# A change to a kernel

A Trainium2 kernel in raw Bass. Each change is traced through the code before it is run; then its result is given, and at the end why.

## The inputs

The reference program's inputs, by name, type and shape:

~~~text
x: float32 [32, 32, 512]
cond_512: float32 [32, 64]
L0_cond_weights: float32 [4, 32, 32, 3]
L0_cond_biases: float32 [4, 32]
L0_cond_mod_w: float32 [4, 32, 64]
L0_cond_mod_b: float32 [4, 32]
L0_attn_w_qkv: float32 [1536, 512]
L0_attn_b_qkv: float32 [1536]
L0_attn_w_out: float32 [512, 512]
L0_attn_b_out: float32 [512]
L0_cond2_weights: float32 [4, 32, 32, 3]
L0_cond2_biases: float32 [4, 32]
L0_cond2_mod_w: float32 [4, 32, 64]
L0_cond2_mod_b: float32 [4, 32]
L0_ffn_gate: float32 [8, 16]
L0_ffn_kernel: float32 [512, 512]
L0_ffn_bias: float32 [512]
L0_ffn_lora_A: float32 [16, 32, 512]
L0_ffn_lora_B: float32 [16, 512, 32]
L0_ffn_lora_A_shared: float32 [32, 512]
L0_ffn_lora_B_shared: float32 [512, 32]
~~~

## The kernel

This version passes the check below. Parts that the changes do not touch are left out, as marked.

~~~python
from contextlib import ExitStack
import numpy as np
import concourse.bass as bass
from concourse import mybir
F32 = mybir.dt.float32
F32R = mybir.dt.float32r
ALU = mybir.AluOpType
ACT = mybir.ActivationFunctionType
AX_X = mybir.AxisListType.X
B, C, L = 32, 32, 512
STYLE = 64
TAPS, PH = 3, 4
M = L // PH
MP = M + 2
G, GB = 8, 4
HG = G // 2
NL = 4
TILE_B = (5, 4, 7, 6)
HEADS, HD = 32, 16
NT = L // 128
NQKV = 3 * NT
LORAS, RANK = 16, 32
BANKS = 8
SCALE = 1.0 / float(np.sqrt(C * TAPS ** 2))
EPS = 1e-8
BLUR = [0.125, 0.375, 0.375, 0.125]
BLUR_EDGE = 0.125
QK_SCALE = 1.0 / float(np.sqrt(HD))
C_ALIBI, C_MASK = 0, HEADS * C
C_SEL = C_MASK + 8
N_CONST = C_SEL + C
W_T, W_UP, W_T1, W_T3 = 0, TAPS * NL * C, TAPS * NL * C + TAPS * C, TAPS * NL * C + TAPS * C + PH * C
W_T3B = W_T3 + PH * C
W_CB = W_T3B + PH * C
W_B4, N_W = W_CB + NL, W_CB + NL + C
S_T, S_MB, N_S = NL * PH * C, NL * PH * C + B, NL * PH * C + B + NL
def shape_constants():
    out = np.zeros((128, N_CONST), np.float32)
    slopes = (1.0 / 2.0 ** (np.arange(1, HEADS + 1, dtype=np.float32) * np.float32(8.0 / HEADS))).astype(np.float32)
    k, q = np.arange(C), np.arange(128) % C
    for h in range(HEADS):
        bias = slopes[h] * (k - (C - 1)).astype(np.float32)
        out[:, C_ALIBI + C * h:C_ALIBI + C * h + C] = np.where(q[:, None] >= k[None, :], bias[None, :], np.float32(-1e9))
    for c in range(8):
        out[:, C_MASK + c] = np.arange(128) // HD == c
    out[:, C_SEL:C_SEL + C] = np.tile(np.eye(C), (4, 1))
    return out
def pack_chain(w, b, mw, mb, style):
# ... lines 49 to 51 left out
    out[:, W_T:W_T + TAPS * NL * C] = np.tile(wt.reshape(C, -1), (PH, 1))
    out[:, W_UP:W_UP + TAPS * C] = np.tile(w[1].transpose(0, 2, 1).reshape(C, -1), (PH, 1))
    for at, l, phases in ((W_T1, 0, range(PH)), (W_T3, 2, range(PH)), (W_T3B, 2, TILE_B)):
# ... lines 55 to 58 left out
    out[:, W_CB:W_CB + NL] = np.tile(b.T, (PH, 1))
    out[:, W_B4:W_B4 + C] = b[3][None, :]
    proj[:STYLE, :S_T] = np.tile(mw.transpose(2, 0, 1)[:, :, None, :], (1, 1, PH, 1)).reshape(STYLE, -1)
    proj[:STYLE, S_T:S_MB] = style.T
    proj[:, S_MB:] = np.tile(mb.T, (PH, 1))
    return out, proj
def build(nc, x, xph, chain_w, chain_s, w_qkvT, bqk_d, b_qkv, w_outT, b_out, gates, ffn_w, ffn_b,
          lora_a, lora_bT, lora_asT, lora_bsT, consts, out):
    ctx = ExitStack()
    with ctx:
        def sb(name, shape, dtype=F32):
            return ctx.enter_context(nc.sbuf_tensor(name, shape, dtype))
        def sb_at(name, offset, shape, dtype=F32):
            return nc.alloc_sbuf_tensor_at(name, shape, dtype, offset=offset), offset + 4 * int(np.prod(shape[1:]))
        def sem(name):
            return ctx.enter_context(nc.semaphore(name))
        acc = ctx.enter_context(nc.psum_tensor("acc", [128, BANKS, 512], F32))
        const = sb("const", [128, N_CONST])
        xres = sb("xres", [128, G, L])
        xs = sb("xs", [128, 2, PH, M])
        xp = sb("xp", [128, 2, GB, MP])
        z1a = sb("z1a", [128, 2, GB, M + 1])
        z1b = sb("z1b", [128, 2, GB, M])
# ... lines 82 to 91 left out
        v2 = sb("v2", [128, 2, 2, L])
        S = sb("S", [128, 2, HEADS * C])
# ... lines 94 to 104 left out
        bv_row, bo_row = rows[:, 0, :], rows[:, 1, :]
# ... lines 106 to 116 left out
        taps4 = sb("taps4", [128, 6, C])
        t2 = sb("t2", [128, 2, PH, C])
        t4 = sb("t4", [128, 3, PH, C])
# ... lines 120 to 130 left out
        kff, _ = sb_at("kff", w_at, [128, PH, L])
        kL, at = sb_at("kL", w_at, [128, PH, L], F32R)
        kH, at = sb_at("kH", at, [128, PH, L], F32R)
        aT, at = sb_at("aT", wh_at, [128, PH, G + 1, RANK])
        bT4, at = sb_at("bT4", at, [128, 2, L])
        bT, at = sb_at("bT", at, [64, 2, L])
        axT, at = sb_at("axT", at, [64, 2, 128])
        c2H, at = sb_at("c2H", at, [128, 2, PH * 128], F32R)
        c2L, at = sb_at("c2L", at, [128, 2, PH * 128], F32R)
# ... lines 140 to 148 left out
        scratch = nc.dram_tensor("scratch", (G, 128, PH, M), F32, kind="Internal").ap()
        acc_ready = sem("acc_ready")
        const_in, x_in = sem("const_in"), [sem(f"x_in{i}") for i in range(G)]
        chs_in, chw_in = [sem(f"chs_in{i}") for i in range(2)], [sem(f"chw_in{i}") for i in range(2)]
        wide_in, wqkv_in, wo_in, kff_in, lora_in, gate_in = (
            sem(n) for n in ("wide_in", "wqkv_in", "wo_in", "kff_in", "lora_in", "gate_in"))
        zeros = sem("zeros")
        xs_ready = sem("xs_ready")
        xs_out = [sem(f"xs_out{i}") for i in range(2)]
        xp_in = [sem(f"xp_in{i}") for i in range(2)]
        x_scaled = sem("x_scaled")
        z1b_done, z1_ready = sem("z1b_done"), sem("z1_ready")
        z2_ready, z3_ready = [sem(f"z2_ready{i}") for i in range(2)], [sem(f"z3_ready{i}") for i in range(2)]
        z2_fixed = sem("z2_fixed")
        halo_ready = [sem(f"halo_ready{i}") for i in range(2)]
        ct_ready, q_ready, k_ready, v_ready = (sem(n) for n in ("ct_ready", "q_ready", "k_ready", "v_ready"))
        scored, added, pv_half, cleared = sem("scored"), sem("added"), sem("pv_half"), sem("cleared")
        km_ready = [sem(f"km_ready{t}") for t in range(NT)]
# ... lines 167 to 171 left out
        style_ready, sq_ready, var_read, diag_ready = (sem(n) for n in ("style_ready", "sq_ready", "var_read", "diag_ready"))
        sqrt_ready = sem("sqrt_ready")
        tab_ready, taps_ready, t2_ready, t4_ready, d4_ready = (
            sem(n) for n in ("tab_ready", "taps_ready", "t2_ready", "t4_ready", "d4_ready"))
        w_split, c_split, c2_split, k_split = (sem(n) for n in ("w_split", "c_split", "c2_split", "k_split"))
        bf_in = sem("bf_in")
        lprep = sem("lprep")
        def of(c, names):
            steps = []
            for name in names.split():
                kind, g = name.split(".")
                steps.append((kind, c, int(g)))
            return steps
        order = of(0, "PA.0 PB.0 L1.0 PC.0 L2.0 L2.1 L1.2 L3.0 L2.2 L2.3 L4.0 L4.1 L3.2") + of(1, "PA.0")
        order += of(0, "QK.0 L1.4 V.0 V.1 L4.2 L2.4 L4.3 L2.5 SC.0 L1.6 L3.4 L2.6 SC.1")
        order += of(0, "QK.2 PV.0 V.2 L2.7 OUT.0 L4.4 SC.2 PV.1 V.3 L4.5 OUT.1 L3.6 SC.3")
        order += of(0, "QK.4 PV.2 V.4 L4.6 OUT.2 SC.4 PV.3 V.5 L4.7 OUT.3 SC.5")
        order += of(0, "QK.6") + of(1, "PB.0") + of(0, "PV.4 V.6 OUT.4") + of(1, "PC.0 L1.0") + of(0, "SC.6 PV.5")
        order += of(1, "L2.0") + of(0, "V.7") + of(1, "L2.1 L1.2") + of(0, "OUT.5") + of(1, "L3.0")
        order += of(0, "SC.7") + of(1, "L2.2 L2.3") + of(0, "PV.6") + of(1, "L4.0") + of(0, "OUT.6") + of(1, "L4.1")
        order += of(0, "PV.7") + of(1, "L3.2") + of(0, "OUT.7")
        order += of(1, "LORA.0 LORA.1 L4.2 LORA.2 LORA.3 L4.3 AX.0 L1.4 AX.1 Y.0 AX.2 Y.1 L2.4 L2.5 L1.6 L3.4 AX.3 L2.6 "
                       "Y.2 L2.7 L4.4 Y.3 L4.5 AX.4 L3.6 Y.4 AX.5 L4.6 L4.7 Y.5 AX.6 AX.7 Y.6 Y.7")
        banks_of = {"PA": 1, "PB": 1, "PC": 2, "L1": 2, "L2": 2, "L3": 4, "L4": 1, "LORA": 1, "QK": 4, "V": 1, "SC": 2, "PV": 1,
                    "OUT": 1, "AX": 1, "Y": 1}
        first_use, n = {}, 0
        for step in order:
            first_use[step] = n
            n += banks_of[step[0]]
        exp_after, norm_after, turn_after = {}, {}, {}
        for g in range(G):
            at = order.index(("SC", 0, g))
            exp_after[at + 1] = g
            later = at + {4: 5}.get(g, 4 - g % 2)
            norm_after[later] = g
            turn_after[max(later, order.index(("PV", 0, g - 1)) if g else 0)] = g
        assert len(exp_after) == len(norm_after) == len(turn_after) == G
        def bank(step, i=0):
            return acc[:, (first_use[step] + i) % BANKS, :]
        def take(pe, step, i=0):
            u = first_use[step] + i
            if u >= BANKS:
                reader, value = released[u - BANKS]
                pe.wait_ge(reader, value)
            return bank(step, i)
        def filled(eng, step, i=0):
            eng.wait_ge(acc_ready, first_use[step] + i + 1)
            return bank(step, i)
        def nth(c, g):
            return 8 * c + g + 1
        def by_dve(c, g):
            return (c, g) in [(0, 0), (0, 1), (0, 2), (0, 3), (1, 4), (1, 5), (1, 6), (1, 7)]
        def z1_free(eng, c, g):
            before = nth(c, g) - 3
            if before >= 0:
                eng.wait_ge(acc_ready, first_use[("L2", before // G, before % G)] + 2)
        def halo_free(eng, c, g):
            before = nth(c, g) - 3
            if before >= 0:
                eng.wait_ge(acc_ready, first_use[("L4", before // G, before % G)] + 1)
        def readers(step):
            kind, c, g = step
            return {
                "PA": lambda: [(style_ready, c + 1)],
                "PB": lambda: [(var_read, c + 1)],
                "PC": lambda: [(d4_ready, c + 1), (d4_ready, c + 1)],
                "L1": lambda: [(z1_ready, nth(c, g)), (z1_ready, nth(c, g + 1))],
                "L2": lambda: [(z2_ready[i], nth(c, g)) for i in range(2)],
                "L3": lambda: [(z3_ready[i % 2], nth(c, g + i // 2)) for i in range(4)],
                "L4": lambda: [(ct_ready, nth(c, g))],
                "LORA": lambda: [(lprep, g + 2)],
                "QK": lambda: [(k_ready, g + 1), (k_ready, g + 2), (q_ready, g + 1), (q_ready, g + 2)],
                "V": lambda: [(v_ready, g + 1)],
                "SC": lambda: [(scored, 2 * g + 1), (scored, 2 * g + 2)],
                "PV": lambda: [(oT_ready, g + 1)],
                "OUT": lambda: [(added, g + 1)],
                "AX": lambda: [(ax_ready, g + 1)],
                "Y": lambda: [(y_ready, g + 1)],
            }[kind]()
# ... lines 251 to 254 left out
        def _(sp):
            def input_free(c, g):
                before = nth(c, g) - 3
                if before >= 0:
                    pair = before % G - before % 2
                    sp.wait_ge(acc_ready, first_use[("L1", before // G, pair)] + 2)
            def first_input(g):
                input_free(0, g)
                sp.dma_start(xp[:, g % 2, :, 1:1 + M], xph[g]).then_inc(xp_in[g % 2], 16)
            def second_input(g):
                sp.wait_ge(xs_out[g % 2], 16 * (g // 2 + 1))
                input_free(1, g)
                for p in range(PH):
                    sp.dma_start(xp[32 * p:32 * p + 32, g % 2, :, 1:1 + M],
                                 scratch[g, :, p, :].rearrange("(b c) m -> c b m", b=GB)).then_inc(xp_in[g % 2], 16)
# ... lines 270 to 315 left out
        def _(pe):
            mm = nc.tensor.matmul
            def project_style(step, c):
                a = take(pe, step)
                pe.wait_ge(chs_in[c], 16)
                for l in range(NL):
                    last = mm(a[:, B * l:B * l + B], mwT[:, l, :], styT, start=True, stop=True)
                last.then_inc(acc_ready, 1)
            def sum_squares(step, c):
                a = take(pe, step)
                pe.wait_ge(sq_ready, c + 1)
                for l in range(NL):
                    last = mm(a[:, B * l:B * l + B], w2sum[:, l].rearrange("p a b -> p (a b)"), sq[:, l, :],
                              start=True, stop=True)
                last.then_inc(acc_ready, 1)
            def demod_rows(step, c):
                pe.wait_ge(diag_ready, c + 1)
                if c == 0:
                    pe.wait_ge(zeros, 2)
                for i in range(2):
                    a = take(pe, step, i)
                    mm(a, scale32[:, :], d4diag[:, i],
                       start=True, stop=True).then_inc(acc_ready, 1)
# ... lines 339 to 346 left out
                def before(i):
                    return mm(a[i][0:32, :], wT[96:128, 2, 0, :], xp[96:128, (g + i) % 2, :, 0:M], start=False,
                              stop=False, tile_position=(96, 0), skip_group_check=True)
                def after(i):
                    return mm(a[i][96:128, :], wT[0:32, 0, 0, :], xp[0:32, (g + i) % 2, :, 2:2 + M], start=False,
                              stop=True, tile_position=(0, 96), skip_group_check=True)
# ... lines 353 to 356 left out
            def layer2(step, c, g):
                a, b = take(pe, step, 0), take(pe, step, 1)
                pe.wait_ge(z1_ready, nth(c, g))
                for i, (out_, src) in enumerate(((a, z1a[:, g % 2, :, 0:M]), (b, z1b[:, g % 2]))):
                    mm(out_, t2[:, i].rearrange("p a b -> p (a b)"), src, start=True, stop=True).then_inc(acc_ready, 1)
# ... lines 362 to 369 left out
                def edge_product(i, tile, src, dst, tap, shift):
                    return mm(a[i][tile][dst:dst + 32, :], wT[src:src + 32, tap, 2, :],
                              z[i][1 - tile][src:src + 32, :, shift:shift + M], start=False, stop=shift == 1,
                              tile_position=(src, dst), skip_group_check=True)
                def before_0(i):
                    return edge_product(i, 0, 64, 0, 2, 0)
                def after_7(i):
                    return edge_product(i, 1, 0, 64, 0, 2)
                def after_3(i):
                    return edge_product(i, 0, 32, 96, 0, 1)
                def before_4(i):
                    return edge_product(i, 1, 96, 32, 2, 1)
# ... lines 382 to 389 left out
            def layer4(step, c, g):
                a = take(pe, step)
                for tile in range(2):
                    pe.wait_ge(halo_ready[tile], nth(c, g))
                for b in range(GB):
                    o = a[:, 128 * b:128 * b + 128]
                    for i, z in enumerate((z3[:, 0, g % 2, b, 1:1 + M], z3[:, 1, g % 2, b, 1:1 + M], halo[:, g % 2, b, :])):
                        last = mm(o, z, t4[:, i].rearrange("p a b -> p (a b)"), start=i == 0, stop=i == 2)
                last.then_inc(acc_ready, 1)
            def lora(step, i):
                a = take(pe, step)
                if i == 0:
                    pe.wait_ge(lora_in, 16 * 5)
                    pe.wait_ge(lprep, 1)
                if i < 2:
                    for half in range(2):
                        for t in range(4):
                            lhs = la_nat[:, t, :].rearrange("p (m s) -> p s m", s=PH)[:, 2 * i + half, :]
                            last = mm(a[:, 256 * half:256 * half + 256], lhs, gmat[:, t].rearrange("p g r -> p (g r)"),
                                      start=t == 0, stop=t == 3)
                else:
                    h = i - 2
                    for t in range(4):
                        last = mm(a, gmat[:, t, 4 * h:4 * h + 4, :].rearrange("p g r -> p (g r)"), lbT[:, t, :], start=t == 0, stop=t == 3)
                last.then_inc(acc_ready, 1)
            def split_products(out, moving, stationary, first=True):
                high, low = 0, 1
                n = 0
                for s in range(PH):
                    for x, y in ((high, high), (high, low), (low, high)):
                        last = mm(out, stationary[x][:, s], moving[y][:, s], start=first and n == 0,
                                  stop=n == 3 * PH - 1, skip_group_check=not first)
                        n += 1
                return last
            def keys_queries(step, g):
                if g == 0:
                    pe.wait_ge(w_split, PH)
                pe.wait_ge(c_split, g + 2)
                at = g % HG
                tokens = [z[:, at:at + 2].rearrange("p g s n -> p s g n") for z in (cH, cL)]
                for i in range(4):
                    a = take(pe, step, i)
                    for t in range(2):
                        col = (NT * (1 - i // 2) + 2 * (i % 2) + t) * 128
                        last = split_products(a[:, 256 * t:256 * t + 256], tokens,
                                              (wH[:, :, col:col + 128], wL[:, :, col:col + 128]))
                    last.then_inc(acc_ready, 1)
            def values_of_tokens(step, g):
                a = take(pe, step)
                split_products(a, (wH[:, :, 2 * L:3 * L], wL[:, :, 2 * L:3 * L]),
                               (cH[:, g % HG], cL[:, g % HG])).then_inc(acc_ready, 1)
            def scores(step, g):
                a = [take(pe, step, 0), take(pe, step, 1)]
                pe.wait_ge(q_ready, g - g % 2 + 2)
                for t in range(NT):
                    pe.wait_ge(km_ready[t], g + 1)
                    for b in range(GB):
                        last = mm(a[t // 2][32 * b:32 * b + 32, 256 * (t % 2):256 * (t % 2) + 256],
                                  qT[:, t, g % 2, 32 * b:32 * b + 32], km[:, t, :, 32 * b:32 * b + 32],
                                  start=True, stop=True, tile_position=(0, 32 * b))
                    if t % 2:
                        last.then_inc(acc_ready, 1)
# ... lines 452 to 465 left out
            def output(step, g):
                a = take(pe, step)
                if g == 0:
                    pe.wait_ge(wo_in, 16)
                pe.wait_ge(oT_ready, g + 1)
                for t in range(NT):
                    last = mm(a, oT[:, g % 2, 128 * t:128 * t + 128], woT[:, t, :], start=t == 0, stop=t == NT - 1)
                last.then_inc(acc_ready, 1)
            def low_rank(step, g):
                a = take(pe, step)
                if g == 0:
                    pe.wait_ge(lprep, 5)
                pe.wait_ge(ct_ready, nth(1, g))
                for s in range(PH):
                    for i, gi in enumerate((g, G)):
                        last = mm(a[32 * i:32 * i + 32, 0:128], aT[:, s, gi, :], cT[:, g % HG, s, :], start=s == 0, stop=s == 3,
                                  tile_position=(0, 32 * i))
                last.then_inc(acc_ready, 1)
            def feed_forward(step, g):
                a = take(pe, step)
                pe.wait_ge(ax_ready, g + 1)
                pe.wait_ge(bt_ready, g + 1)
                mm(a, axT[0:64, g % 2, :], bT[0:64, g % 2, :], start=True, stop=False, skip_group_check=True)
                if g == 0:
                    pe.wait_ge(k_split, 1)
                pe.wait_ge(c2_split, g + 1)
                parts = [z[:, g % 2].rearrange("p (s n) -> p s n", s=PH) for z in (c2H, c2L)]
                split_products(a, (kH, kL), parts, first=False).then_inc(acc_ready, 1)
            for step in order:
# ... lines 495 to 512 left out
                elif kind == "L4":
                    if g == 0:
                        pe.wait_ge(t4_ready, c + 1)
                    layer4(step, c, g)
                elif kind == "LORA":
# ... lines 518 to 533 left out
        def _(act):
            def scaled(dst, step, i, c, g, layer, pad=1):
                a = filled(act, step, i)
                for b in range(GB):
                    at = GB * g + b
                    last = nc.scalar.activation(dst[:, b, pad:pad + M], a[:, M * b:M * b + M], ACT.Identity,
                                                bias=tabB[:, layer, at:at + 1], scale=tabA[:, layer, at:at + 1])
                return last
            def exponentials(g):
                act.wait_ge(shifted, g + 1)
                nc.scalar.activation(S[:, g % 2, :], S[:, g % 2, :], ACT.Exp).then_inc(exp_done, 1)
            def input_to_z1(step, c, g):
                for i in range(2):
                    z1_free(act, c, g + i)
                    scaled(z1b[:, (g + i) % 2], step, i, c, g + i, 0, pad=0).then_inc(z1b_done, 1)
            nc.scalar.dma_start(chw[:, :], chain_w[0]).then_inc(chw_in[0], 16)
            for n, step in enumerate(order):
                kind, c, g = step
                if kind == "PB":
                    act.wait_ge(var_read, c + 1)
                    nc.scalar.activation(dv[:, 1].rearrange("p a b -> p (a b)"), dv[:, 0].rearrange("p a b -> p (a b)"),
                                         ACT.Sqrt).then_inc(sqrt_ready, 1)
                elif kind == "L1":
                    if g == 0:
                        act.wait_ge(tab_ready, c + 1)
                    input_to_z1(step, c, g)
                elif kind == "L2":
                    for i in range(1 if by_dve(c, g) else 2):
                        scaled(z2[:, i, g % 2], step, i, c, g, 1).then_inc(z2_ready[i], 1)
                elif kind == "L3":
                    for g2 in (g, g + 1):
                        for tile in range(1 if by_dve(c, g) else 2):
                            z = z3[:, tile, g2 % 2]
                            scaled(z, step, 2 * (g2 - g) + tile, c, g2, 2).then_inc(z3_ready[tile], 1)
                            act.wait_ge(z3_ready[tile], nth(c, g2))
                            halo_free(act, c, g2)
                            rows_ = slice(64 * tile, 64 * tile + 64)
                            at = 0 if tile else 2
                            nc.scalar.activation(halo[rows_, g2 % 2], z[rows_, :, at:at + M],
                                                 ACT.Copy).then_inc(halo_ready[tile], 1)
                elif kind == "PV":
                    a = filled(act, step)
                    nc.scalar.activation(oT[:, g % 2, :], a, ACT.Copy).then_inc(oT_ready, 1)
                elif kind == "AX":
                    a = filled(act, step)
                    nc.scalar.activation(axT[0:64, g % 2, :], a[0:64, 0:128], ACT.Copy).then_inc(ax_ready, 1)
                    if g >= 2:
                        act.wait_ge(acc_ready, first_use[("Y", 1, g - 2)] + 1)
                    if g == 0:
                        act.wait_ge(lprep, 5)
                    q = 32 * (g % 4)
                    nc.scalar.activation(bT[0:32, g % 2, :], bT4[q:q + 32, g // 4, :], ACT.Copy).then_inc(bt_ready, 1)
                if n in exp_after:
                    exponentials(exp_after[n])
        @block.gpsimd
        def _(pool):
            tt = nc.gpsimd.tensor_tensor
            steps = [0]
            def after(ins):
                steps[0] += 1
                ins.then_inc(pool_done, 1)
                pool.wait_ge(pool_done, steps[0])
            def masked_keys(g):
                mask = const[:, C_MASK:C_MASK + 8].unsqueeze(2).broadcast_to((128, 8, 128))
                if g >= 1:
                    pool.wait_ge(acc_ready, first_use[("SC", 0, g - 1)] + 2)
                for t in range(NT):
                    pool.wait_ge(k_ready, g - g % 2 + t // 2 + 1)
                    tt(km[:, t], kT[:, t, g % 2, :].unsqueeze(1).broadcast_to((128, 8, 128)), mask,
                       ALU.mult).then_inc(km_ready[t], 1)
                    pool.wait_ge(km_ready[t], g + 1)
            after(nc.gpsimd.memset(z1a[96:128, :, :, 0], 0.0))
            after(nc.gpsimd.memset(z1a[0:32, :, :, M], 0.0))
# ... lines 607 to 612 left out
            last.then_inc(zeros, 1)
            pool.wait_ge(zeros, 1)
            nc.gpsimd.memset(t2[:, :, :, :], 0.0)
            nc.gpsimd.memset(t4[:, :, :, :], 0.0)
            nc.gpsimd.memset(scale32[:, :], SCALE).then_inc(zeros, 1)
            pool.wait_ge(zeros, 2)
            nc.gpsimd.memset(pblk[:, :, :, :].rearrange("p a b c -> p (a b c)"), 0.0).then_inc(cleared, 1)
            pool.wait_ge(cleared, 1)
            for step in order:
                kind, c, g = step
                if kind == "PB":
                    pool.wait_ge(taps_ready, 2 * c + 1)
                    for row, (pa, pb) in enumerate(((0, 4), (1, 1), (2, 2), (-1, 3))):
                        q = slice(32 * row, 32 * row + 32)
# ... lines 627 to 629 left out
                        for odd in range(2):
                            at = lo + 1 - odd - 2 * pb + 2
                            tile = nc.gpsimd.tensor_copy(t2[q, 1, lo - PH + odd:hi - PH:2, :],
                                                         taps2[q, at:at + hi - lo - 1:2, :])
                            if (row, odd) < (PH - 1, 1):
                                after(tile)
                    tile.then_inc(t2_ready, 1)
                    pool.wait_ge(t2_ready, c + 1)
                elif kind == "PC":
                    pool.wait_ge(taps_ready, 2 * c + 2)
                    for p in range(PH):
                        q = slice(32 * p, 32 * p + 32)
                        for i, n in enumerate((p, TILE_B[p], p + 8 if p < 2 else TILE_B[p] - 8)):
                            ss = [s for s in range(PH) if 0 <= 3 - n + 2 * s <= 5]
                            r0 = 3 - n + 2 * ss[0]
                            tile = nc.gpsimd.tensor_copy(t4[q, i, ss[0]:ss[-1] + 1, :],
                                                         taps4[q, r0:r0 + 2 * len(ss) - 1:2, :])
                            if (p, i) < (PH - 1, 2):
                                after(tile)
                    tile.then_inc(t4_ready, 1)
                    pool.wait_ge(t4_ready, c + 1)
                    if c == 0:
                        nc.gpsimd.memset(v2[:, :, :, :].rearrange("p a b c -> p (a b c)"), 0.0).then_inc(cleared, 1)
                        pool.wait_ge(cleared, 2)
                elif kind == "L2":
                    pool.wait_ge(z2_ready[0], nth(c, g))
                    pool.wait_ge(z2_ready[1], nth(c, g))
                    at = slice(GB * g, GB * g + GB)
                    first, last = z2[0:32, 0, g % 2, :, 1], z2[64:96, 1, g % 2, :, M]
                    after(tt(first, first, edge[0:32, at], ALU.subtract))
                    tt(last, last, edge[64:96, at], ALU.subtract).then_inc(z2_fixed, 1)
                    pool.wait_ge(z2_fixed, nth(c, g))
                elif kind == "QK":
                    masked_keys(g)
                elif kind == "SC" and g % 2 == 0:
                    masked_keys(g + 1)
                elif kind == "AX":
                    if g == 0:
                        pool.wait_ge(bf_in, 16)
                    pool.wait_ge(xs_ready, g + 1)
                    tt(xres[:, g, :], xres[:, g, :], bf_row, ALU.add).then_inc(xf_ready, 1)
                    pool.wait_ge(xf_ready, g + 1)
        @block.vector
        def _(dve):
            v = nc.vector
            tt, stt, ts, copy = v.tensor_tensor, v.scalar_tensor_tensor, v.tensor_scalar, v.tensor_copy
            links = [0]
            def link(ins):
                links[0] += 1
                ins.then_inc(dve_done, 1)
                dve.wait_ge(dve_done, links[0])
            def scale_first(g):
                dve.wait_ge(xp_in[g % 2], 16 * (g // 2 + 1))
                part = xp[:, g % 2, :, 1:1 + M]
                tt(part, part, stab2[:, 0, 0, GB * g:GB * g + GB].unsqueeze(2).broadcast_to((128, GB, M)), ALU.mult).then_inc(x_scaled, 1)
            def scale_second(g):
                if g >= 2:
                    dve.wait_ge(xs_out[g % 2], 16 * (g // 2))
                ts(xs[:, g % 2], xres[:, g, :].rearrange("p (m s) -> p s m", s=PH), sin[:, g:g + 1], None,
                   ALU.mult).then_inc(xs_ready, 1)
            def style_scales(step, c):
# ... lines 691 to 693 left out
                tt(stab2[:, c], a[:, 0:NL * B].rearrange("p (l b) -> p l b", l=NL),
                   mbr.unsqueeze(2).broadcast_to((128, NL, B)), ALU.add).then_inc(style_ready, 1)
                dve.wait_ge(style_ready, c + 1)
                if c == 0:
                    tt(sq[:, :, :], stab2[0:32, 0], stab2[0:32, 0], ALU.mult).then_inc(sq_ready, 1)
                    scale_first(0)
                else:
# ... lines 701 to 703 left out
            def square_sums(c):
                dve.wait_ge(chw_in[c], 16)
                taps = wT[0:32].rearrange("p k l o -> p k (l o)")
                link(tt(w2sq, taps, taps, ALU.mult))
                link(v.tensor_reduce(w2one, w2sq.rearrange("p k n -> p n k"), AX_X, ALU.add))
                copy(w2sum[:, :, :, :], w2one.rearrange("p (l o) -> p l o", l=NL).unsqueeze(2).broadcast_to((32, NL, PH, C)))
            def tables(step, c):
                stab = stab2[:, c]
                v.memset(taps4[:, :, :], 0.0)
                link(v.memset(taps2[:, :, :], 0.0))
                for j in range(4):
                    dst = taps2[:, 3 - j:6 - j, :]
                    tap = stt(dst, w_up[:], 2.0 * BLUR[j], dst, ALU.mult, ALU.add)
                    if j < 3:
                        link(tap)
                tap.then_inc(taps_ready, 1)
                a = filled(dve, step)
                flat = [dv[:, i].rearrange("p a b -> p (a b)") for i in range(3)]
                ts(flat[0], a[:, 0:NL * B], SCALE * SCALE, EPS, ALU.mult, ALU.add).then_inc(var_read, 1)
                dve.wait_ge(var_read, c + 1)
                d = dd[:, :, :].rearrange("p a b -> p (a b)")
                if c == 0:
                    scale_first(1)
                dve.wait_ge(sqrt_ready, c + 1)
                link(v.reciprocal(flat[1], flat[1]))
                link(tt(flat[2], flat[1], flat[1], ALU.mult))
                link(tt(flat[2], flat[2], flat[0], ALU.mult))
                link(ts(flat[2], flat[2], -0.5, 1.5, ALU.mult, ALU.add))
                link(tt(d, flat[1], flat[2], ALU.mult))
                b = [cbr[:, l:l + 1] for l in range(NL)]
                stt(tabA[:, 0, :], dd[:, 0, :], SCALE, dd[:, 1, :], ALU.mult, ALU.mult)
                ts(tabB[:, 0, :], dd[:, 1, :], b[0], None, ALU.mult)
                stt(tabA[:, 1, :], stab[:, 1, :], SCALE, stab[:, 2, :], ALU.mult, ALU.mult)
                ts(tabB[:, 1, :], stab[:, 2, :], b[1], 2.0, ALU.mult, ALU.mult)
                ts(edge[:, :], stab[:, 2, :], b[1], 2.0 * BLUR_EDGE, ALU.mult, ALU.mult)
                stt(tabA[:, 2, :], dd[:, 2, :], SCALE, stab[:, 3, :], ALU.mult, ALU.mult)
                ts(tabB[:, 2, :], stab[:, 3, :], b[2], None, ALU.mult).then_inc(tab_ready, 1)
                if c == 0:
                    dve.wait_ge(const_in, 16)
                for i in range(2):
                    last = tt(d4diag[:, i].rearrange("p j (b o) -> p j b o", o=C),
                              dd[0:32, 3, 16 * i:16 * i + 16].rearrange("p (j b) -> p j b", b=4).unsqueeze(3).broadcast_to((32, 4, 4, C)),
                              const[0:32, C_SEL:C_SEL + C].unsqueeze(1).unsqueeze(1).broadcast_to((32, 4, 4, C)), ALU.mult)
                last.then_inc(diag_ready, 1)
                for j in range(4):
                    dst = taps4[:, 3 - j:6 - j, :]
                    tap = stt(dst, wT[:, :, 3, :], BLUR[j], dst, ALU.mult, ALU.add)
                    if j < 3:
                        link(tap)
                tap.then_inc(taps_ready, 1)
            def scale_rows(step, c):
                for i in range(2):
                    a = filled(dve, step, i)
                    last = copy(d4row[:, 16 * i:16 * i + 16, :].rearrange("p b o -> p (b o)"), a)
                last.then_inc(d4_ready, 1)
            def lora_gates():
                dve.wait_ge(gate_in, 16)
                sel = const[:, C_SEL:C_SEL + C].unsqueeze(1).broadcast_to((128, G, RANK))
                for t in range(4):
                    last = tt(gmat[:, t], gsm[:, t, :].unsqueeze(2).broadcast_to((128, G, RANK)), sel, ALU.mult)
                last.then_inc(lprep, 1)
            def lora(step, i):
                a = filled(dve, step)
                if i < 2:
                    copy(aT[:, 2 * i:2 * i + 2, 0:G, :], a.rearrange("p (s g r) -> p s g r", s=2, g=G)).then_inc(lprep, 1)
                else:
                    copy(bT4[:, i - 2, :], a).then_inc(lprep, 1)
            def shifted_phases(c, g):
                for g in (g, g + 1):
                    a, b = z1a[:, g % 2], z1b[:, g % 2]
                    dve.wait_ge(z1b_done, nth(c, g))
                    copy(a[96:128, :, 1:M], b[96:128, :, 0:M - 1])
                    link(copy(a[0:96, :, 0:M], b[0:96]))
                    copy(b[0:32], a[0:32, :, 1:1 + M]).then_inc(z1_ready, 1)
            def scaled_tile_b(z, ready, step, i, c, g, layer):
                a = filled(dve, step, i)
                for b in range(GB):
                    at = GB * g + b
                    last = ts(z[:, 1, g % 2, b, 1:1 + M], a[:, M * b:M * b + M], tabA[:, layer, at:at + 1],
                              tabB[:, layer, at:at + 1], ALU.mult, ALU.add)
                last.then_inc(ready, 1)
            def down_out(step, c, g):
                a = filled(dve, step)
                view = cT[:, g % HG].rearrange("p s (b o) -> p b s o", b=GB)
                for b in range(GB):
                    last = tt(view[:, b], a[:, 128 * b:128 * b + 128].rearrange("p (s o) -> p s o", s=PH),
                              d4row[:, GB * g + b, :].unsqueeze(1).broadcast_to((128, PH, C)), ALU.mult)
                link(last)
                flat = cT[:, g % HG].rearrange("p s (b o) -> p (s b) o", b=GB)
                whole = tt(flat, flat, b4row[:, :].unsqueeze(1).broadcast_to((128, PH * GB, C)), ALU.add)
                whole.then_inc(ct_ready, 1)
                if c == 0:
                    dve.wait_ge(ct_ready, g + 1)
                    split(cH[:, g % HG], cL[:, g % HG], cT[:, g % HG]).then_inc(c_split, 1)
            def split(high, low, whole):
                link(copy(high, whole))
                return tt(low, whole, high.bitcast(F32), ALU.subtract)
            def split_weights(s):
                if s == 0:
                    dve.wait_ge(wqkv_in, 16)
                split(wH[:, s, :], wL[:, s, :], wqkvT[:, s, :]).then_inc(w_split, 1)
            def split_second(g):
                if g >= 2:
                    dve.wait_ge(acc_ready, first_use[("Y", 1, g - 2)] + 1)
                dve.wait_ge(ct_ready, nth(1, g))
                split(c2H[:, g % 2], c2L[:, g % 2], cT[:, g % HG].rearrange("p s n -> p (s n)")).then_inc(c2_split, 1)
            def keys_queries(step, g):
                if g == 0:
                    dve.wait_ge(wide_in, 48)
                for i in range(4):
                    a = filled(dve, step, i)
                    half, is_q = i % 2, i // 2
                    bias = bqk[:, NT * (1 - is_q) + 2 * half:NT * (1 - is_q) + 2 * half + 2]
                    tt((qT if is_q else kT)[:, 2 * half:2 * half + 2].rearrange("p t g n -> p t (g n)"),
                       a.rearrange("p (t n) -> p t n", t=2), bias.unsqueeze(2).broadcast_to((128, 2, 256)),
                       ALU.add).then_inc(q_ready if is_q else k_ready, 1)
            def values_of_tokens(step, g):
                if g == 0:
                    dve.wait_ge(cleared, 2)
                a = filled(dve, step)
                for e in range(2):
                    pick = lambda ap: ap.rearrange("p (n e d) -> p e n d", e=2, d=HD)[:, e]
                    last = tt(pick(v2[:, g % 2, e, :]), pick(a), pick(bv_row), ALU.add)
                last.then_inc(v_ready, 1)
            def scores(step, g):
                for i in range(2):
                    a = filled(dve, step, i)
                    half = slice(512 * i, 512 * i + 512)
                    stt(S[:, g % 2, half], a, QK_SCALE, const[:, C_ALIBI + 512 * i:C_ALIBI + 512 * i + 512], ALU.mult,
                        ALU.add).then_inc(scored, 1)
                dve.wait_ge(scored, 2 * g + 2)
                rows_ = S[:, g % 2, :].rearrange("p (h k) -> p h k", k=C)
                link(v.tensor_reduce(stat[:, 0, g % 2, :], rows_, AX_X, ALU.max))
                tt(rows_, rows_, stat[:, 0, g % 2, :].unsqueeze(2).broadcast_to((128, HEADS, C)), ALU.subtract).then_inc(shifted, 1)
            def normalise(g):
                dve.wait_ge(exp_done, g + 1)
                rows_ = S[:, g % 2, :].rearrange("p (h k) -> p h k", k=C)
                link(v.tensor_reduce(stat[:, 1, g % 2, :], rows_, AX_X, ALU.add))
                link(v.reciprocal(stat[:, 1, g % 2, :], stat[:, 1, g % 2, :]))
                link(tt(rows_, rows_, stat[:, 1, g % 2, :].unsqueeze(2).broadcast_to((128, HEADS, C)), ALU.mult))
            def turn(g):
                for r2 in range(2):
                    if g >= 1:
                        if r2 == 0:
                            dve.wait_ge(pv_half, g)
                        else:
                            dve.wait_ge(acc_ready, first_use[("PV", 0, g - 1)] + 1)
                    for b in range(GB):
                        q = slice(32 * b, 32 * b + 32)
                        last = v.transpose(pblk[q, r2, :, 32 * b:32 * b + 32],
                                           S[q, g % 2, 512 * r2:512 * r2 + 512].rearrange("p (h k) -> p h k", k=C))
                    last.then_inc(pblk_ready, 1)
            def residual(step, g):
                a = filled(dve, step)
                dve.wait_ge(x_in[g], 16)
                tt(xres[:, g, :], xres[:, g, :], a, ALU.add).then_inc(added, 1)
                dve.wait_ge(added, g + 1)
                link(tt(xres[:, g, :], xres[:, g, :], bo_row, ALU.add))
                scale_second(g)
            def last_sum(step, g):
                a = filled(dve, step)
                dve.wait_ge(xf_ready, g + 1)
                if g >= 2:
                    dve.wait_ge(y_out[g % 2], 16 * (g // 2))
                else:
                    dve.wait_ge(xs_out[g], 16 * (G // 2))
                tt(yout[:, g % 2, :], a, xres[:, g, :], ALU.add).then_inc(y_ready, 1)
            weights_after = {order.index(step): s for s, step in enumerate(of(0, "PC.0 L2.0 L2.1 L2.2"))}
            scale_after = {order.index(step): g for g, step in zip(range(2, G), of(0, "PC.0 L2.0 L2.2 L2.3 L2.4 L2.5"))}
            for n, step in enumerate(order):
# ... lines 874 to 876 left out
                elif kind == "PB":
                    tables(step, c)
                elif kind == "PC":
                    scale_rows(step, c)
                elif kind == "LORA":
                    lora(step, g)
                elif kind == "L1":
                    shifted_phases(c, g)
                elif kind == "L2" and by_dve(c, g):
                    if g % HG == 0:
                        dve.wait_ge(tab_ready, c + 1)
                    scaled_tile_b(z2, z2_ready[1], step, 1, c, g, 1)
                elif kind == "L3" and by_dve(c, g):
                    for i in range(2):
                        scaled_tile_b(z3, z3_ready[1], step, 2 * i + 1, c, g + i, 2)
                        dve.wait_ge(z3_ready[1], nth(c, g + i))
                        halo_free(dve, c, g + i)
                        copy(halo[64:128, (g + i) % 2], z3[64:128, 1, (g + i) % 2, :, 0:M]).then_inc(halo_ready[1], 1)
                elif kind == "L4":
                    down_out(step, c, g)
                elif kind == "QK":
                    keys_queries(step, g)
                elif kind == "V":
                    values_of_tokens(step, g)
                elif kind == "SC":
                    scores(step, g)
                elif kind == "OUT":
                    residual(step, g)
                    if g == HG - 1:
                        square_sums(1)
                        tt(sq[:, :, :], stab2[0:32, 1], stab2[0:32, 1], ALU.mult).then_inc(sq_ready, 1)
                elif kind == "PV" and g == G - 1:
                    lora_gates()
                    dve.wait_ge(kff_in, 16)
                    split(kH[:, :, :], kL[:, :, :], kff[:, :, :]).then_inc(k_split, 1)
                elif kind == "AX":
                    split_second(g)
                elif kind == "Y":
                    last_sum(step, g)
                if n in norm_after:
                    normalise(norm_after[n])
# ... lines 918 to 923 left out
_INS = ["x", "cond_512"] + [f"L0_{c}_{n}" for c in ("cond", "cond2") for n in ("weights", "biases", "mod_w", "mod_b")] + [
    "L0_attn_w_qkv", "L0_attn_b_qkv", "L0_attn_w_out", "L0_attn_b_out", "L0_ffn_gate", "L0_ffn_kernel", "L0_ffn_bias",
    "L0_ffn_lora_A", "L0_ffn_lora_B", "L0_ffn_lora_A_shared", "L0_ffn_lora_B_shared"]
def kernel(**inputs):
# ... lines 928 to 953 left out
    d = {n: nc.dram_tensor("in_" + n, a.shape, mybir.dt.from_np(a.dtype), kind="ExternalInput").ap() for n, a in arrays.items()}
    out = nc.dram_tensor("out", (B, C, L), F32, kind="ExternalOutput").ap()
# ... lines 956 to 962 left out
~~~

## The check

Each version is built for the chip and then run in the instruction-level simulator with its race detector on. The run must end, and the outputs must be finite and agree with the reference within bounds. A version can fail by a data race, a semaphore race, a deadlock, NaN or inf, wrong values, a read of memory that it has not written, or a refusal by the build. The simulator fills memory that was never written with NaN and refuses most reads of bytes that still belong to an earlier tile.

## Change 1, to the kernel above

~~~diff
--- before.py
+++ after.py
@@ -157,7 +157,7 @@
         xs_out = [sem(f"xs_out{i}") for i in range(2)]
         xp_in = [sem(f"xp_in{i}") for i in range(2)]
         x_scaled = sem("x_scaled")
-        z1b_done, z1_ready = sem("z1b_done"), sem("z1_ready")
+        z1b_done, z1a_done, z1_ready = sem("z1b_done"), sem("z1a_done"), sem("z1_ready")
         z2_ready, z3_ready = [sem(f"z2_ready{i}") for i in range(2)], [sem(f"z3_ready{i}") for i in range(2)]
         z2_fixed = sem("z2_fixed")
         halo_ready = [sem(f"halo_ready{i}") for i in range(2)]
@@ -175,6 +175,7 @@
             sem(n) for n in ("tab_ready", "taps_ready", "t2_ready", "t4_ready", "d4_ready"))
         w_split, c_split, c2_split, k_split = (sem(n) for n in ("w_split", "c_split", "c2_split", "k_split"))
         bf_in = sem("bf_in")
+        x_biased = sem("x_biased")
         lprep = sem("lprep")
         def of(c, names):
             steps = []
@@ -183,14 +184,14 @@
                 steps.append((kind, c, int(g)))
             return steps
         order = of(0, "PA.0 PB.0 L1.0 PC.0 L2.0 L2.1 L1.2 L3.0 L2.2 L2.3 L4.0 L4.1 L3.2") + of(1, "PA.0")
-        order += of(0, "QK.0 L1.4 V.0 V.1 L4.2 L2.4 L4.3 L2.5 SC.0 L1.6 L3.4 L2.6 SC.1")
+        order += of(0, "L1.4 QK.0 V.0 V.1 L4.2 L2.4 L4.3 L2.5 SC.0 L1.6 L3.4 L2.6 SC.1")
         order += of(0, "QK.2 PV.0 V.2 L2.7 OUT.0 L4.4 SC.2 PV.1 V.3 L4.5 OUT.1 L3.6 SC.3")
         order += of(0, "QK.4 PV.2 V.4 L4.6 OUT.2 SC.4 PV.3 V.5 L4.7 OUT.3 SC.5")
         order += of(0, "QK.6") + of(1, "PB.0") + of(0, "PV.4 V.6 OUT.4") + of(1, "PC.0 L1.0") + of(0, "SC.6 PV.5")
         order += of(1, "L2.0") + of(0, "V.7") + of(1, "L2.1 L1.2") + of(0, "OUT.5") + of(1, "L3.0")
-        order += of(0, "SC.7") + of(1, "L2.2 L2.3") + of(0, "PV.6") + of(1, "L4.0") + of(0, "OUT.6") + of(1, "L4.1")
-        order += of(0, "PV.7") + of(1, "L3.2") + of(0, "OUT.7")
-        order += of(1, "LORA.0 LORA.1 L4.2 LORA.2 LORA.3 L4.3 AX.0 L1.4 AX.1 Y.0 AX.2 Y.1 L2.4 L2.5 L1.6 L3.4 AX.3 L2.6 "
+        order += of(0, "SC.7") + of(1, "L2.2 L2.3") + of(0, "PV.6") + of(1, "L4.0") + of(0, "OUT.6") + of(1, "L4.1 L3.2")
+        order += of(0, "PV.7") + of(1, "LORA.0") + of(0, "OUT.7")
+        order += of(1, "LORA.1 L4.2 LORA.2 LORA.3 L4.3 AX.0 L1.4 AX.1 Y.0 AX.2 Y.1 L2.4 L2.5 L1.6 L3.4 AX.3 L2.6 "
                        "Y.2 L2.7 L4.4 Y.3 L4.5 AX.4 L3.6 Y.4 AX.5 L4.6 L4.7 Y.5 AX.6 AX.7 Y.6 Y.7")
         banks_of = {"PA": 1, "PB": 1, "PC": 2, "L1": 2, "L2": 2, "L3": 4, "L4": 1, "LORA": 1, "QK": 4, "V": 1, "SC": 2, "PV": 1,
                     "OUT": 1, "AX": 1, "Y": 1}
@@ -201,8 +202,8 @@
         exp_after, norm_after, turn_after = {}, {}, {}
         for g in range(G):
             at = order.index(("SC", 0, g))
-            exp_after[at + 1] = g
-            later = at + {4: 5}.get(g, 4 - g % 2)
+            exp_after[at + {7: 4}.get(g, 1)] = g
+            later = at + {4: 5, 7: 6}.get(g, 4 - g % 2)
             norm_after[later] = g
             turn_after[max(later, order.index(("PV", 0, g - 1)) if g else 0)] = g
         assert len(exp_after) == len(norm_after) == len(turn_after) == G
@@ -229,6 +230,8 @@
             before = nth(c, g) - 3
             if before >= 0:
                 eng.wait_ge(acc_ready, first_use[("L4", before // G, before % G)] + 1)
+        def acts_copies(c, g):
+            return sum(not by_dve(*divmod(n, G)) for n in range(nth(c, g)))
         def readers(step):
             kind, c, g = step
             return {
@@ -545,7 +548,14 @@
             def input_to_z1(step, c, g):
                 for i in range(2):
                     z1_free(act, c, g + i)
-                    scaled(z1b[:, (g + i) % 2], step, i, c, g + i, 0, pad=0).then_inc(z1b_done, 1)
+                    a, b, n_ = z1a[:, (g + i) % 2], z1b[:, (g + i) % 2], nth(c, g + i)
+                    scaled(b, step, i, c, g + i, 0, pad=0).then_inc(z1b_done, 1)
+                    if not by_dve(c, g):
+                        act.wait_ge(z1b_done, n_)
+                        nc.scalar.activation(a[96:128, :, 1:M], b[96:128, :, 0:M - 1], ACT.Copy)
+                        nc.scalar.activation(a[0:96, :, 0:M], b[0:96], ACT.Copy).then_inc(z1a_done, 1)
+                        act.wait_ge(z1a_done, acts_copies(c, g + i))
+                        nc.scalar.activation(b[0:32], a[0:32, :, 1:1 + M], ACT.Copy).then_inc(z1_ready, 1)
             nc.scalar.dma_start(chw[:, :], chain_w[0]).then_inc(chw_in[0], 16)
             for n, step in enumerate(order):
                 kind, c, g = step
@@ -635,22 +645,6 @@
                                 after(tile)
                     tile.then_inc(t2_ready, 1)
                     pool.wait_ge(t2_ready, c + 1)
-                elif kind == "PC":
-                    pool.wait_ge(taps_ready, 2 * c + 2)
-                    for p in range(PH):
-                        q = slice(32 * p, 32 * p + 32)
-                        for i, n in enumerate((p, TILE_B[p], p + 8 if p < 2 else TILE_B[p] - 8)):
-                            ss = [s for s in range(PH) if 0 <= 3 - n + 2 * s <= 5]
-                            r0 = 3 - n + 2 * ss[0]
-                            tile = nc.gpsimd.tensor_copy(t4[q, i, ss[0]:ss[-1] + 1, :],
-                                                         taps4[q, r0:r0 + 2 * len(ss) - 1:2, :])
-                            if (p, i) < (PH - 1, 2):
-                                after(tile)
-                    tile.then_inc(t4_ready, 1)
-                    pool.wait_ge(t4_ready, c + 1)
-                    if c == 0:
-                        nc.gpsimd.memset(v2[:, :, :, :].rearrange("p a b c -> p (a b c)"), 0.0).then_inc(cleared, 1)
-                        pool.wait_ge(cleared, 2)
                 elif kind == "L2":
                     pool.wait_ge(z2_ready[0], nth(c, g))
                     pool.wait_ge(z2_ready[1], nth(c, g))
@@ -659,10 +653,32 @@
                     after(tt(first, first, edge[0:32, at], ALU.subtract))
                     tt(last, last, edge[64:96, at], ALU.subtract).then_inc(z2_fixed, 1)
                     pool.wait_ge(z2_fixed, nth(c, g))
+                    if g == 0:
+                        pool.wait_ge(taps_ready, 2 * c + 2)
+                        for p in range(PH):
+                            q = slice(32 * p, 32 * p + 32)
+                            for i, n in enumerate((p, TILE_B[p], p + 8 if p < 2 else TILE_B[p] - 8)):
+                                ss = [s for s in range(PH) if 0 <= 3 - n + 2 * s <= 5]
+                                r0 = 3 - n + 2 * ss[0]
+                                tile = nc.gpsimd.tensor_copy(t4[q, i, ss[0]:ss[-1] + 1, :],
+                                                             taps4[q, r0:r0 + 2 * len(ss) - 1:2, :])
+                                if (p, i) < (PH - 1, 2):
+                                    after(tile)
+                        tile.then_inc(t4_ready, 1)
+                        pool.wait_ge(t4_ready, c + 1)
+                        if c == 0:
+                            nc.gpsimd.memset(v2[:, :, :, :].rearrange("p a b c -> p (a b c)"), 0.0).then_inc(cleared, 1)
+                            pool.wait_ge(cleared, 2)
                 elif kind == "QK":
                     masked_keys(g)
                 elif kind == "SC" and g % 2 == 0:
                     masked_keys(g + 1)
+                elif kind == "V":
+                    if g == 0:
+                        pool.wait_ge(wide_in, 48)
+                    pool.wait_ge(x_in[g], 16)
+                    tt(xres[:, g, :], xres[:, g, :], bo_row, ALU.add).then_inc(x_biased, 1)
+                    pool.wait_ge(x_biased, g + 1)
                 elif kind == "AX":
                     if g == 0:
                         pool.wait_ge(bf_in, 16)
@@ -709,7 +725,6 @@
                 copy(w2sum[:, :, :, :], w2one.rearrange("p (l o) -> p l o", l=NL).unsqueeze(2).broadcast_to((32, NL, PH, C)))
             def tables(step, c):
                 stab = stab2[:, c]
-                v.memset(taps4[:, :, :], 0.0)
                 link(v.memset(taps2[:, :, :], 0.0))
                 for j in range(4):
                     dst = taps2[:, 3 - j:6 - j, :]
@@ -745,6 +760,8 @@
                               dd[0:32, 3, 16 * i:16 * i + 16].rearrange("p (j b) -> p j b", b=4).unsqueeze(3).broadcast_to((32, 4, 4, C)),
                               const[0:32, C_SEL:C_SEL + C].unsqueeze(1).unsqueeze(1).broadcast_to((32, 4, 4, C)), ALU.mult)
                 last.then_inc(diag_ready, 1)
+            def last_taps():
+                link(v.memset(taps4[:, :, :], 0.0))
                 for j in range(4):
                     dst = taps4[:, 3 - j:6 - j, :]
                     tap = stt(dst, wT[:, :, 3, :], BLUR[j], dst, ALU.mult, ALU.add)
@@ -855,10 +872,9 @@
                     last.then_inc(pblk_ready, 1)
             def residual(step, g):
                 a = filled(dve, step)
-                dve.wait_ge(x_in[g], 16)
+                dve.wait_ge(x_biased, g + 1)
                 tt(xres[:, g, :], xres[:, g, :], a, ALU.add).then_inc(added, 1)
                 dve.wait_ge(added, g + 1)
-                link(tt(xres[:, g, :], xres[:, g, :], bo_row, ALU.add))
                 scale_second(g)
             def last_sum(step, g):
                 a = filled(dve, step)
@@ -881,11 +897,16 @@
                 elif kind == "LORA":
                     lora(step, g)
                 elif kind == "L1":
-                    shifted_phases(c, g)
+                    if by_dve(c, g):
+                        shifted_phases(c, g)
+                    if (c, g) == (1, 0):
+                        last_taps()
                 elif kind == "L2" and by_dve(c, g):
                     if g % HG == 0:
                         dve.wait_ge(tab_ready, c + 1)
                     scaled_tile_b(z2, z2_ready[1], step, 1, c, g, 1)
+                    if (c, g) == (0, 0):
+                        last_taps()
                 elif kind == "L3" and by_dve(c, g):
                     for i in range(2):
                         scaled_tile_b(z3, z3_ready[1], step, 2 * i + 1, c, g + i, 2)
@@ -894,6 +915,8 @@
                         copy(halo[64:128, (g + i) % 2], z3[64:128, 1, (g + i) % 2, :, 0:M]).then_inc(halo_ready[1], 1)
                 elif kind == "L4":
                     down_out(step, c, g)
+                    if (c, g) == (1, 1):
+                        lora_gates()
                 elif kind == "QK":
                     keys_queries(step, g)
                 elif kind == "V":
@@ -905,8 +928,8 @@
                     if g == HG - 1:
                         square_sums(1)
                         tt(sq[:, :, :], stab2[0:32, 1], stab2[0:32, 1], ALU.mult).then_inc(sq_ready, 1)
-                elif kind == "PV" and g == G - 1:
-                    lora_gates()
+                elif kind == "LORA" and g == 1:
+                    lora(step, g)
                     dve.wait_ge(kff_in, 16)
                     split(kH[:, :, :], kL[:, :, :], kff[:, :, :]).then_inc(k_split, 1)
                 elif kind == "AX":
~~~

### Trace

1. The hunks in order.
 - New semaphores `z1a_done` and `x_biased`.
 - `order`: L1.4 moves ahead of QK.0; in chain 1, L3.2 goes before PV.7, and LORA.0 between PV.7 and OUT.7.
 - Softmax placement for g=7: exp at SC.7+4, normalise at +6.
 - New helper `acts_copies`.
 - ACT `input_to_z1` makes the z1a/z1b shifted copies for groups that are not `by_dve`, and increments `z1_ready`.
 - Pool: the t4 build and the `v2` memset move from PC to L2 g=0; a new V branch adds `bo_row` to `xres`.
 - DVE: the taps4 work becomes `last_taps`, called at (0,L2.0) and (1,L1.0).
 - DVE `residual` waits `x_biased` and loses its bias add.
 - DVE: `shifted_phases` only where `by_dve`; `lora_gates` moves to L4 (1,1).
 - DVE: the branch `kind == "PV" and g == G - 1` becomes `kind == "LORA" and g == 1`, which holds the kff split.

2. Do the ACT copies count correctly? `acts_copies(c, g)` sums over n = 0..8c+g. (0,4) gives 1, (0,7) gives 4, (1,0) gives 5, (1,3) gives 8. The test `by_dve(c, g)` uses the pair's even g; pairs (0,0), (0,2), (1,4), (1,6) stay with DVE and both members always agree. `z1a_done` is incremented once per ACT group, so each wait matches. The copy that overwrites `b[0:32]` follows `act.wait_ge(z1a_done, ...)`, so its read of a is ordered.

3. `z1_ready` now has two incrementing engines. Can the fifth increment (ACT, 0,4) arrive before DVE's fourth? ACT first passes `filled` for L1.4; PE issues L1.4 after L2.3, whose `pe.wait_ge(z1_ready, nth(c, g))` needs 4. At the return, DVE's 13th needs `z1b_done` 13, hence L1.4 of chain 1, hence PE past L2.3 with `z1_ready` 12. Both handovers are ordered by PE.

4. ACT now writes z1a. Who read the slot before? For (0,4), `z1_free` gives before=2 and waits `first_use[("L2",0,2)] + 2`, so both matmuls of the previous user are complete. Column M of z1a[0:32] comes from Pool's memset; PE waited `zeros` 2 at PC.0 before L1.4 was issued, so ACT's read there is ordered. SBUF fp32 copies at partitions 0 and 96 are ordinary ScalarE operands.

5. Banks on the new tail. Chain 1 L3.2 needs four banks whose former users, eight uses back, are L2.2 (2) and L2.3 (2), released by `z2_ready`. PV.7 reuses PV.6's (`oT_ready`), LORA.0 reuses L4.0's, OUT.7 reuses OUT.6's (`added`), LORA.1 reuses L4.1's. Each reader comes earlier on its engine, so no cycle forms. L3.2 remains after L4.1, so z3 is free.

6. Softmax 7: SC.7 at position p, exp at p+4 (L4.0), normalise and turn at p+6 (L4.1), PV.7 at p+8. The PV.6 copy on ACT sits at p+3, ahead of the exp. DVE serves OUT.6 at p+5, before `turn`. PV.7 gets its transposed block before any engine needs PV.7's result. This ordering holds.

7. Does `last_taps` meet Pool's need in time? Chain 0: DVE L2.0 increments `z2_ready[1]`, then writes taps4 and brings `taps_ready` to 2; Pool waits `z2_ready`, fixes the edges, then waits 2. Chain 1: DVE's PB brings 3, L1.0 brings 4, and Pool waits 4 at L2.0. The memset of taps4 in chain 1 against Pool's chain 0 reads: DVE waited `cleared` 2 at V.0, incremented after those reads. Pool's chain 1 t4 writes follow `z2_ready` for (1,0), so L4.7 of chain 0 is done on PE. `v2` is cleared before DVE's V.0 wait needs it, since (0,L2.0) precedes V.0. These close.

8. The moved bias: Pool waits `wide_in` 48 and `x_in[g]`, adds, and counts `x_biased` g+1; `residual` waits g+1. V.g precedes OUT.g for every g. The issue points of the `x_in` loads are in left-out lines and are not judged. The values differ only by rounding order.

9. `lora_gates` moves to DVE L4 (1,1), before LORA.0, so `lprep` 1 exists when PE's `lora` waits `lprep` 1. The later lprep values 2..5 come from LORA.0..3 in order. gmat's address lines are left out. `aT` lies on the wH address, and V.7, the last wH reader, precedes LORA.0 on PE.

10. Which branch does DVE take for LORA.1? The chain contains, unchanged and earlier, `elif kind == "LORA":` with `lora(step, g)`. The new `elif kind == "LORA" and g == 1:` stands later in the same if/elif chain. For g = 0, 1, 2, 3 the first one matches, so the second can never be taken. Its contents, `lora(step, g)`, `dve.wait_ge(kff_in, 16)` and `split(kH..., kL..., kff...).then_inc(k_split, 1)`, are never emitted. The old block was keyed on PV with g == 7, which nothing earlier in the printed chain caught, and it has been replaced.

11. Who else increments `k_split`? The only increment printed is in that dead branch. The left-out lines at the loop head (three, before `elif kind == "PB"`) and after `normalise` cannot be read, but the printed one was the split's own increment and moved with it. PE at Y.0: `if g == 0: pe.wait_ge(k_split, 1)`. Its value stays 0. PE stops after the first Y.0 matmul, so `acc_ready` never reaches Y.0's count. DVE waits in `filled` at Y.0, ACT waits for Y.0 at AX.2, and no `y_ready` arrives. kH and kL are never read, because the wait sits in front of their products; wrong values and NaN are not reached.

12. Forecast: the run stalls at Y.0 on every schedule, with `k_split` at 0. Steps 2 to 9 found no race or semaphore fault met earlier; the riskiest of those, the shared `z1_ready`, is ordered by PE's L2.3 waits. The expected failure is a deadlock.

Verdict before the run: it deadlocks (chance of passing: 2 in 100).

### Result

The version deadlocked.

~~~text
DeadlockException: Deadlock detected!
simulate(): machine quiescent with 15 timeline(s) still parked — deadlock:
  Core 0: PE is stuck at I-1722 (EventSemaphore, just before kernel.py:423): k_split (Sem176) is 0 and must be >= 1. Nothing found on this core adds to it.
  Core 0: PL is stuck at I-2892 (EventSemaphore, just before kernel.py:653): z2_read
~~~

## Trying a fix

Steps 10 and 11 found this fault: PE is parked on `k_split`, which is 0 and must be >= 1. PL's own line, about `z2_read`, is cut. The split must run where LORA.1 is dispatched, so it belongs inside the earlier `LORA` branch.

~~~diff
--- before.py
+++ after.py
@@ -897,4 +897,7 @@
                 elif kind == "LORA":
                     lora(step, g)
+                    if g == 1:
+                        dve.wait_ge(kff_in, 16)
+                        split(kH[:, :, :], kL[:, :, :], kff[:, :, :]).then_inc(k_split, 1)
                 elif kind == "L1":
                     if by_dve(c, g):
@@ -929,8 +932,4 @@
                         square_sums(1)
                         tt(sq[:, :, :], stab2[0:32, 1], stab2[0:32, 1], ALU.mult).then_inc(sq_ready, 1)
-                elif kind == "LORA" and g == 1:
-                    lora(step, g)
-                    dve.wait_ge(kff_in, 16)
-                    split(kH[:, :, :], kL[:, :, :], kff[:, :, :]).then_inc(k_split, 1)
                 elif kind == "AX":
                     split_second(g)
~~~

DVE reaches the reachable branch at LORA.1, evacuates once, then splits and brings `k_split` to 1 before PE needs it at Y.0. The `lprep` counts stay the same. The new wait on `kff_in` rests on a load in left-out lines, but it now stands later than in the passing kernel. A hidden fault could lie past Y.0, in the later chain 1 groups; the shared counts there look ordered, so a pass is expected. Chance of passing: 88 in 100.

The patched version passed the check.

The run confirms that the version passes with the split emitted under LORA.1; it was not run on a chip. The patch cures the fault and gives up nothing of the change: its first hunk restores the producer, and its second removes lines that were never emitted. That `kff_in` arrives in time rested on left-out lines, as the forecast says. "Before PE needs it" is not guaranteed: PE waits there if the split is later.

## Why change 1 failed

The deciding rule is Python's elif order, read from the code: one arm runs for each step, the first that matches, whatever a later arm adds to the condition. The block was formerly keyed on `kind == "PV" and g == G - 1`, a kind that no printed earlier arm catches; that protected it. A chip would hang too (not run): the Trainium skill's page "Debugging Trainium Hangs" names an unsatisfiable semaphore wait as a cause.

The trace in hindsight. Step 10 decided it by asking which arm LORA.1 takes; step 11 carried it to PE's wait at Y.0.

Step 11 errs on one detail: "ACT waits for Y.0 at AX.2". In ACT's AX arm, `a = filled(act, step)` comes first, and AX.2 follows Y.0 on PE, so ACT stops waiting for AX.2's own bank count and never gets to its Y.0 wait.

The counts in steps 2, 3, 5, 6 and 7 recount correctly. Step 8 left the `x_in` issue points open, step 9 left gmat's address open, and step 11 noted unread lines that might increment `k_split`. The message settles the last; the patched version keeps the moves of steps 8 and 9 and passes.

To carry over. When a block of one engine's step loop is moved under a new `elif` condition, check whether an earlier arm of the same chain already takes the steps that the block is meant for, then find the emitted increment for each wait that the block served.
